# A change to a kernel

A Trainium2 kernel in raw Bass. Each change is traced through the code before it is run; then its result is given, and at the end why.

## The inputs

From the reference program:

~~~python
kernel_name = 'mk_xattn_ffn_d4_seqx_r8_913e8e'
~~~

The reference program's inputs, by name, type and shape:

~~~text
x: float32 [8, 256, 128]
ctx_1024: float32 [8, 64, 128]
L0_xattn_Wq: float32 [128, 128]
L0_xattn_Wkv: float32 [128, 16]
L0_xattn_Wo: float32 [128, 128]
L0_ffn_norm_g: float32 [128]
L0_ffn_norm_b: float32 [128]
L0_ffn_slot_g: float32 [128]
L0_ffn_slot_b: float32 [128]
L0_ffn_scale: float32 [1]
L0_ffn_slot_embeds: float32 [16, 64, 128]
L0_ffn_Wg: float32 [16, 128, 256]
L0_ffn_bg: float32 [16, 256]
L0_ffn_Wu: float32 [16, 128, 256]
L0_ffn_bu: float32 [16, 256]
L0_ffn_Wd: float32 [16, 256, 128]
L0_ffn_bd: float32 [16, 128]
L1_xattn_w_sim: float32 [384]
L1_xattn_b_sim: float32 [1]
L1_xattn_W_qv: float32 [512, 128]
L1_xattn_b_qv: float32 [128]
L1_ffn_gate_w: float32 [64, 128]
L1_ffn_gate_bias: float32 [64]
L1_ffn_Wg: float32 [64, 88, 128]
L1_ffn_Wu: float32 [64, 88, 128]
L1_ffn_Wd: float32 [64, 128, 88]
L1_ffn_Sg: float32 [176, 128]
L1_ffn_Su: float32 [176, 128]
L1_ffn_Sd: float32 [128, 176]
L2_xattn_Wq_w: float32 [128, 128]
L2_xattn_Wq_b: float32 [128]
L2_xattn_Wk_w: float32 [128, 128]
L2_xattn_Wk_b: float32 [128]
L2_xattn_Wv_w: float32 [128, 128]
L2_xattn_Wv_b: float32 [128]
L2_ffn_router_w: float32 [8, 128]
L2_ffn_w1: float32 [128, 1536]
L2_ffn_w2: float32 [1536, 128]
L3_xattn_Wk: float32 [128, 128]
L3_xattn_Wv: float32 [128, 128]
L3_xattn_bv: float32 [128]
L3_xattn_Wq: float32 [128, 128]
L3_xattn_bq: float32 [128]
L3_xattn_Wo: float32 [128, 128]
L3_xattn_bo: float32 [128]
L3_ffn_w1: float32 [512, 128]
L3_ffn_conv_w: float32 [512, 1, 3]
L3_ffn_conv_b: float32 [512]
L3_ffn_w2: float32 [128, 512]
~~~

## The kernel

This version passes the check below. Parts that the changes do not touch are left out, as marked.

~~~python
from contextlib import ExitStack
import concourse.bass as bass
from concourse import mybir
ALU = mybir.AluOpType
ACT = mybir.ActivationFunctionType
AX = mybir.AxisListType
F32 = mybir.dt.float32
BF16 = mybir.dt.bfloat16
F32R = mybir.dt.float32r
P = 128
B, N, D = 8, 256, 128
C = 64
T = B * N
NT = T // P
TB = N // P
NG = NT // 4
# ... lines 17 to 20 left out
E1, I1 = 64, 88
NC1 = E1 * I1 // P
G1 = 8
RG = 4
# ... lines 25 to 40 left out
def build_program(nc, A, out):
    with ExitStack() as ctx:
        def sb(name, shape, dt=F32):
            return ctx.enter_context(nc.sbuf_tensor(name, shape, dt))
        def sem(name):
            return ctx.enter_context(nc.semaphore(name))
        psum = ctx.enter_context(nc.psum_tensor("psum", [P, 8, 512], F32))
# ... lines 48 to 51 left out
        ident = sb("ident", [P, P])
# ... lines 53 to 78 left out
        gw1 = sb("gw1", [P, E1])
        gbias = sb("gbias", [P, E1])
# ... lines 81 to 100 left out
        with ExitStack() as first:
            egu = first.enter_context(nc.sbuf_tensor("egu", [P, 2, 2 * F0], F32))
            edn = first.enter_context(nc.sbuf_tensor("edn", [P, 2, F0], F32))
            tail = first.enter_context(nc.sbuf_tensor("tail", [P, TAIL], F32))
        w2r = sb("w2r", [P, 2, NC2, 2 * P], F32R)
        taken = [0]
        def carve(*shape, dt=F32):
            n = 1
            for k in shape:
                n *= k
            words = n if dt == F32 else (n + 1) // 2
            if taken[0] < ARENA < taken[0] + words:
                taken[0] = ARENA
            v = arena[:, taken[0]:taken[0] + words] if taken[0] < ARENA else tail[:, taken[0] - ARENA:taken[0] - ARENA + words]
            taken[0] += words
            assert taken[0] <= ARENA + TAIL, taken[0]
            if dt != F32:
                v = v.bitcast(dt)
            if len(shape) == 2:
                v = v.rearrange("p (a b) -> p a b", a=shape[0])
            elif len(shape) == 3:
                v = v.rearrange("p (a b c) -> p a b c", a=shape[0], b=shape[1])
            elif len(shape) == 4:
                v = v.rearrange("p (a b c d) -> p a b c d", a=shape[0], b=shape[1], c=shape[2])
            return v
# ... lines 126 to 144 left out
        taken[0] = 0
        PT = carve(NC0, T)
        eo_from = taken[0]
        slotsT = carve(E0, B, S0)
        taken[0] = eo_from
        eo = carve(NC0, B, D + 1)
        rinvA = carve(NT)
        at_experts = taken[0]
# ... lines 153 to 157 left out
        taken[0] = at_experts
# ... lines 159 to 164 left out
        taken[0] = at_experts + B * 2 * S0
# ... lines 166 to 168 left out
        taken[0] = 0
# ... lines 170 to 186 left out
        in_routing = taken[0]
        taken[0] = 0
        rwb = carve(RG, T)
        silS = carve(2 * NG, 512)
        taken[0] = max(taken[0], in_routing)
        sc1 = carve(NT, E1)
        sfc = carve(NT, E1)
        t1 = carve(NT, E1)
        t2 = carve(NT, E1)
        t3 = carve(NT, E1)
        gs = carve(NT, G1)
        gkeep = carve(NT, G1)
# ... lines 199 to 212 stand in the diff
        v2 = carve(B, D)
        s2 = carve(NT, C)
        e2 = carve(NT, C)
# ... lines 216 to 219 left out
        taken[0] = 0
# ... lines 221 to 231 left out
        taken[0] = 0
# ... lines 233 to 236 left out
        taken[0] = max(taken[0], 9776)
# ... lines 238 to 244 left out
        taken[0] = 24096
        sel2 = carve(2, P, dt=BF16)
        w2q = carve(NC3, D, dt=BF16)
        taken[0] = 8192
        convB = carve(3, HID3)
        taken[0] = 10464
        w3f = carve(3, HID3)
        taken[0] = 19432
        conv_bias = carve(HID3)
        taken[0] = 12000
# ... lines 255 to 277 left out
        wgu_hi = sem("wgu_hi")
        wgu_lo = sem("wgu_lo")
        wdn_hi = sem("wdn_hi")
# ... lines 281 to 287 stand in the diff
        ranking = sem("ranking")
        sgu_halves = sem("sgu_halves")
        rstd_three = sem("rstd_three")
# ... lines 291 to 355 left out
        qv_ready = sem("qv_ready")
        rl_mm = sem("rl_mm")
# ... lines 358 to 369 stand in the diff
        gate_ready = sem("gate_ready")
        up_ready = sem("up_ready")
# ... lines 372 to 404 left out
        gi_sb = sem("gi_sb")
        l2_ready = sem("l2_ready")
# ... lines 407 to 412 stand in the diff
            return (L == 0 and g > 0) or (L == 1 and g < NG - 1) or (L == 5 and g < 1) or (L in (4, 6) and g in (1, 3))
        STATS_BY_POOL = ((1, 0), (1, 1))
# ... lines 415 to 433 left out
        def sgu(half, w, c=None):
            at = slice(SH1 * I1 * w, SH1 * I1 * (w + 1)) if c is None else slice(SH1 * I1 * w + I1 * c, SH1 * I1 * w + I1 * (c + 1))
# ... lines 436 to 446 left out
        def twice(ap):
            return ap.rearrange("p (b j) -> p b j", j=C).unsqueeze(2).broadcast_to([P, ap.shape[1] // C, 2, C])
# ... lines 449 to 467 left out
        def _(sp):
            xt = A["x"].rearrange("(t p) d -> p t d", p=P)
            sp.dma_start(X[:, 0:4, :], xt[:, 0:4, :]).then_inc(x_in[0], 16)
            for dst, src in ((ctxT[:, :], A["ctxT"]), (wk0[:, :], A["wk0"])):
                sp.dma_start(dst, src).then_inc(w_k0, 16)
            sp.dma_start(wq0[:, :], A["wq0"]).then_inc(w_l0, 16)
            sp.dma_start(X[:, 4:8, :], xt[:, 4:8, :]).then_inc(x_in[1], 16)
            for dst, src in ((ctxTd, A["ctxTd"]), (wv0[:, :], A["wv0"])):
                sp.dma_start(dst, src).then_inc(w_l0, 16)
            for g in range(2, NG):
                sp.dma_start(X[:, 4 * g:4 * g + 4, :], xt[:, 4 * g:4 * g + 4, :]).then_inc(x_in[g], 16)
            for dst, src in ((slot_raw, A["slots"].rearrange("(t p) d -> p t d", p=P)), (cols[:, 0:NCOL], A["cols"]),
                             (scal[:, :], A["scal"].partition_broadcast(P)), (wo0[:, :], A["wo0"]), (ebias[:, :, :], A["ebias"]),
                             (rows[:, :, :], A["rows"].partition_broadcast(P))):
                sp.dma_start(dst, src).then_inc(w_slots, 16)
            for k in range(2):
                sp.dma_start(egu[:, k, :], A["egu"][k, :, :]).then_inc(egu_in[k], 16)
                sp.dma_start(edn[:, k, :], A["edn"][k, :, :]).then_inc(edn_in[k], 16)
            sp.dma_start(gbias[:, :], A["gbias"].partition_broadcast(P)).then_inc(w_rest, 16)
            for dst, name in ((wqv, "wqv"), (gw1, "gw1"), (sgT, "sgT"), (suT, "suT"), (sdT, "sdT"), (wq2, "wq2"), (wk2, "wk2"),
                              (wv2, "wv2"), (rw2, "rw2"), (wq3, "wq3"), (wk3, "wk3"), (wv3, "wv3"), (wo3, "wo3")):
                whole = dst[:, :, :] if len(A[name].shape) == 3 else dst[:, :]
                sp.dma_start(whole, A[name]).then_inc(w_rest, 16)
            def load_egu(e, k, free):
                sp.wait_ge(wgu_lo, free)
                sp.dma_start(egu[:, k, :], A["egu"][bass.ds(e, 1), :, :].rearrange("a p n -> (a p) n")).then_inc(egu_in[k], 16)
            def load_edn(e, k, free):
                sp.wait_ge(ed_ready, free)
                sp.dma_start(edn[:, k, :], A["edn"][bass.ds(e, 1), :, :].rearrange("a p n -> (a p) n")).then_inc(edn_in[k], 16)
# ... lines 497 to 499 left out
            sp.wait_ge(eg_ready, 1)
            sp.dma_start(w1f, A["w1f"]).then_inc(w_rest, 16)
            sp.dma_start(w2f, A["w2f"]).then_inc(w_rest, 16)
            with sp.Fori(1, E0 // 2 - 1) as i:
# ... lines 504 to 508 left out
            sp.wait_ge(x_done, 2 * NT)
            sp.dma_start(ctx_tok, A["ctx"].rearrange("(q p) d -> p q d", p=P)).then_inc(ctx_in, 16)
            def load_gu(c, k, free):
                sp.wait_ge(wgu_lo, free + STEPS0)
                sp.dma_start(w1gu(k), A["w1"][bass.ds(c, 1), :, 0:2 * P].rearrange("a p n -> (a p) n")).then_inc(egu_in[k], 16)
            def load_dn(c, k, free):
                sp.wait_ge(wdn_lo, free)
                sp.dma_start(w1dn(k), A["w1"][bass.ds(c, 1), :, 2 * P:3 * P].rearrange("a p n -> (a p) n")).then_inc(edn_in[k], 16)
            for k in range(2):
                load_gu(k, k, 0)
                load_dn(k, k, 0)
            def load_pair(i):
                for k in range(2):
                    load_gu(i * 2 + (k + 2), k, i * 2 + (k + 1))
                    load_dn(i * 2 + (k + 2), k, i * 2 + (k + 1))
# ... lines 524 to 535 stand in the diff
            with sp.Fori(1, NC1 // 2 - 1) as i:
                load_pair(i)
            sp.dma_start(w2all, A["w2"]).then_inc(w2_in, 16)
            sp.wait_ge(ctx_in, 16)
            sp.dma_start(ctx_twice.rearrange("p b j -> p (b j)"), A["ctxTd"]).then_inc(ctx_in, 16)
            ot = out.rearrange("(t p) d -> p t d", p=P)
            parts = ((0, 4), (4, 8), (8, 12), (12, 14), (14, 15), (15, 16))
            for a, b in parts:
                sp.wait_ge(x_done, 7 * NT + b)
                sp.dma_start(ot[:, a:b, :], X[:, a:b, :]).then_inc(out_done, 16)
            sp.wait_ge(out_done, 16 * len(parts))
        @block.gpsimd
        def _(pool):
            step = [0]
            def then(ins):
                step[0] += 1
                ins.then_inc(pool_step, 1)
                pool.wait_ge(pool_step, step[0])
# ... lines 554 to 557 left out
            then(pool.memset(ident[:, :], 0.0))
            pool.affine_select(out=ident[:, :], in_=ident[:, :], compare_op=ALU.not_equal, fill=1.0, base=0,
# ... lines 560 to 575 left out
            pool.tensor_copy(identb[:, :], ident[:, :])
            def ln_power(L, g):
                s = slice(4 * g, 4 * g + 4)
                if L in LAST_ALONE and g == NG - 1:
                    three = slice(NT - 4, NT - 1)
                    s = slice(NT - 1, NT)
# ... lines 582 to 586 left out
                if applied_by_act(L, g):
                    pool.tensor_tensor(stats[:, s, 0], wide(zero[:, :], 4), mv[:, s, 0], ALU.subtract)
# ... lines 589 to 595 left out
                if applied_behind(L, g):
# ... lines 597 to 601 left out
                    then(pool.tensor_tensor(xn[:, s, :], X[:, s, :], wide(mv[:, s, 0:1], 4, D), ALU.subtract))
                    pool.tensor_tensor(xn[:, s, :], xn[:, s, :], wide(rstd[:, s].unsqueeze(2), 4, D), ALU.mult).then_inc(ln_xn, 1)
# ... lines 604 to 606 left out
            def experts0_low():
                gate_up0_low(0, 0, 0)
                def shifted(b, j):
# ... lines 610 to 612 left out
                    pool.tensor_tensor(part, part, wide(shift_row(b).unsqueeze(1), 2, N), ALU.subtract).then_inc(pt_shifted, 1)
                def expert_pair(i, last=False):
                    for k in range(2):
                        for f in range(2):
# ... lines 617 to 619 left out
                            if later(i, 1):
# ... lines 621 to 637 left out
            def experts1_low():
                for m in range(2 * NG):
                    pool.wait_ge(sil_s, m + 1)
                    if m in (0, 3):
                        pool.wait_ge(ranking, 1 + m // 3)
                    pool.tensor_tensor(uS[0:I1, m, :], uS[0:I1, m, :], silS[0:I1, m, :], ALU.mult).then_inc(hs_done, 1)
# ... lines 644 to 660 stand in the diff
                        weights = not (last and ahead == RG)
                        if s % 4 == 1 and weights and (later(j, 1) or s > 1):
# ... lines 663 to 670 stand in the diff
                with pool.Fori(1, NC1 // RG - 1) as j:
                    chunk_group(j)
                chunk_group(NC1 // RG - 1, True)
# ... lines 674 to 677 left out
            def w2_low(part):
                c = slice(NC2 // 2 * part, NC2 // 2 * (part + 1))
# ... lines 680 to 684 left out
            def quantised_norm():
                def scaled(g):
                    s = slice(4 * g, 4 * g + 4)
                    pool.wait_ge(qi_done, 2 * g + 1)
                    pool.tensor_tensor(qa[:, s, :], xn[:, s, :], wide(qs3[:, s].unsqueeze(2), 4, D), ALU.mult).then_inc(ln_rstd, 1)
                for g in range(NG):
                    s = slice(4 * g, 4 * g + 4)
# ... lines 692 to 694 left out
                    then(pool.tensor_tensor(xn[:, s, :], X[:, s, :], wide(mv[:, s, 0:1], 4, D), ALU.subtract))
                    pool.tensor_tensor(xn[:, s, :], xn[:, s, :], wide(rstd[:, s].unsqueeze(2), 4, D), ALU.mult).then_inc(ln_xn, 1)
                    scaled(g)
            for L in range(LAYERS):
                if L == 7:
# ... lines 700 to 703 left out
                    pool.memset(share.bitcast(F32), 1.0 / C).then_inc(pool_made, 1)
                    quantised_norm()
                    continue
                if L == 0:
                    def keys(b):
                        pool.tensor_tensor(kbd[:, b], wide(krep[:, b * C:(b + 1) * C].unsqueeze(1), H0 // 2, C),
                                           wide(rowmask[:, :].unsqueeze(2), H0 // 2, C), ALU.mult).then_inc(kbd_done[1], 1)
# ... lines 711 to 728 left out
                    def token_norm(g):
                        s, half, sq = slice(4 * g, 4 * g + 4), slot_half[:, 0:4, :], slot_sq[:, 0:4, :]
# ... lines 731 to 734 left out
                        then(pool.tensor_tensor(xn[:, s, :], X[:, s, :], wide(mv[:, s, 0:1], 4, D), ALU.subtract))
# ... lines 736 to 740 left out
                        pool.tensor_tensor(xn[:, s, :], xn[:, s, :], wide(rstd[:, s].unsqueeze(2), 4, D), ALU.mult).then_inc(ln_xn, 1)
# ... lines 742 to 745 left out
                    then(pool.tensor_tensor(slot_n, slot_raw, wide(srstd[:, 2, :].unsqueeze(2), ES // P, D), ALU.subtract))
# ... lines 747 to 750 left out
                    pool.tensor_tensor(slot_n, slot_n, wide(srstd[:, 1, :].unsqueeze(2), ES // P, D), ALU.mult).then_inc(se_n, 1)
# ... lines 752 to 757 left out
                if L == 1:
                    for k in range(4 * B):
                        pool.wait_ge(brec_done, k + 1)
                        pool.tensor_tensor(qb[:, k % 4], qb[:, k % 4], wide(recB[:, k % 4].unsqueeze(2), 2, N), ALU.mult)\
# ... lines 762 to 766 left out
                    pool.memset(eo[:, :, :, D:D + 1], 1.0).then_inc(pool_made, 1)
                if L == 2:
                    pool.wait_ge(ln_xn, NG * 2 + NG)
                    pool.wait_ge(bt_norm, 1)
                    pool.tensor_tensor(X[:, :, :], X[:, :, :], wide(rows[:, ROW["qv1_b"], :].unsqueeze(1), NT, D), ALU.add)\
# ... lines 772 to 779 left out
                if L == 4:
# ... lines 781 to 788 left out
                    last.then_inc(pool_made, 1)
                    w2_low(0)
                if L == 5:
                    pool.wait_ge(ln_xn, NG * 5 + NG)
                    for g in range(NG):
                        r = slice(512 * g, 512 * g + 512)
                        pool.wait_ge(xh_hi, E0 + NG + g + 1)
                        pool.tensor_tensor(norm_half(g, 1), xnT[:, r], norm_half(g, 0).bitcast(F32), ALU.subtract).then_inc(xh_lo, 1)
                    pool.wait_ge(rw_done, NG + 1)
# ... lines 798 to 804 left out
        def _(act):
            def copy(dst, src):
                return act.activation(dst, src, ACT.Copy)
# ... lines 808 to 934 left out
            def expert_pair(i, last=False):
                for k in range(2):
                    for f in range(2):
                        n = i * 4 + (2 * k + f)
                        if f == 0:
                            if later(n, 1):
                                gate_up0_high(n + 1, i, k, 1)
                        elif k == 0:
                            gate_up0_high(n + 1, i, 1, 0)
                        elif not last:
# ... lines 945 to 948 left out
                        if f == 0 and later(i, 1):
                            eo_evac(i * 2 + (k - 2), k, i - 1 if k == 0 and later(i, 2) else None)
                        if f == 0 and k == 0 and later(i, 2):
# ... lines 952 to 999 left out
            def gate_up1_high(c, slot, loaded):
                act.wait_ge(egu_in[slot], loaded)
                if later(c, 2):
                    act.wait_ge(up_ready, c * NG - NG)
                copy(wgu[:, slot, 0, :], w1gu(slot)).then_inc(wgu_hi, 1)
            def down1_high(c, slot, loaded):
                act.wait_ge(edn_in[slot], loaded)
                if later(c, 2):
# ... lines 1008 to 1011 left out
            def routed1(hf):
                act.wait_ge(rl_mm, hf + 1)
                act.activation(sc1[:, 8 * hf:8 * hf + 8, :], bank(hf).rearrange("p (t e) -> p t e", e=E1), ACT.Sigmoid).then_inc(rl_sig, 1)
# ... lines 1015 to 1021 left out
            for g in range(NG):
                r = slice(512 * g, 512 * g + 512)
# ... lines 1024 to 1031 left out
            def silu1(n, k):
                act.wait_ge(gate_ready, n + 1)
                if later(n, 2):
                    act.wait_ge(prod_done, n - 1)
                act.activation(sil[:, k, :], bank(k), ACT.Silu).then_inc(nl_done, 1)
            def hidden1_high(n, s):
                act.wait_ge(hid_done, n + 1)
                if later(n, 4):
                    act.wait_ge(down_done, n - 3)
                copy(hh[:, s % 4, 0, :], h1[:, s % 2, :]).then_inc(hh_hi, 1)
            for m in range(2 * NG):
                act.wait_ge(sg_ready, m + 1)
                act.activation(silS[0:I1, m, :], psum[0:I1, 3 + m % 2, :], ACT.Silu)
                copy(uS[0:I1, m, :], psum[0:I1, 5 + m % 2, :]).then_inc(sil_s, 1)
                if m == 5:
                    gate_up1_high(1, 1, 8 * E0 + 16)
            silu1(0, 0)
            silu1(1, 1)
# ... lines 1050 to 1058 stand in the diff
            row_copy(0, 1)
            row_copy(0, 3)
            hidden1_high(0, 0)
            def chunk_group1(j, last=False):
                for s in range(4 * RG):
                    if later(j, 1) or s >= 2:
                        silu1(j * (4 * RG) + s, s % 2)
                    ahead = s // 4 + 1
                    weights = not (last and ahead == RG)
                    if not later(j, 1) and s == 2:
                        row_copy(1, 1)
                    if later(j, 1) or s > 1:
# ... lines 1071 to 1076 stand in the diff
                        down1_high(j * RG + ahead, ahead % 2, j * (8 * RG) + (8 * E0 + 16 * (ahead // 2) + 16))
            chunk_group1(0)
            with act.Fori(1, NC1 // RG - 1) as j:
                chunk_group1(j)
            chunk_group1(NC1 // RG - 1, True)
# ... lines 1082 to 1095 left out
            def w2_high(part):
                c = slice(NC2 // 4 * part, NC2 // 4 * (part + 1))
# ... lines 1098 to 1134 left out
            def tokens5(g):
                r = slice(512 * g, 512 * g + 512)
# ... lines 1137 to 1155 left out
            def hidden2_high(n):
                act.wait_ge(hid_done, DONE1 + n + 1)
                if n >= 4:
# ... lines 1159 to 1167 stand in the diff
            for q in range(NG):
                row2(NG + q)
                hidden2_high(q)
# ... lines 1171 to 1219 left out
            def integers_in(u):
                q, ks = STEPS3[u]
                c = slice(NC3 * ks[0], NC3 * (ks[-1] + 1))
# ... lines 1223 to 1266 left out
        def _(dve):
            step = [0]
            def then(ins):
                step[0] += 1
                ins.then_inc(dve_step, 1)
                dve.wait_ge(dve_step, step[0])
            def ln_stats(L, g):
# ... lines 1274 to 1287 left out
                s = slice(4 * g, 4 * g + 4)
# ... lines 1289 to 1348 left out
            def token_scales(g):
# ... lines 1350 to 1353 left out
                dve.reciprocal(qs3[:, r], rs3[:, r]).then_inc(qi_done, 1)
# ... lines 1355 to 1367 left out
            dve.tensor_tensor(kbd[:, 0], wide(krep[:, 0:C].unsqueeze(1), H0 // 2, C),
                              wide(rowmask[:, :].unsqueeze(2), H0 // 2, C), ALU.mult).then_inc(kbd_done[0], 1)
# ... lines 1370 to 1380 left out
            for t in range(NT + 3):
                if t < NT:
# ... lines 1383 to 1387 left out
                    dve.tensor_tensor(simS[:, t % 2], sim, wide(mx0[:, t % 2, :].unsqueeze(2), H0, C), ALU.subtract).then_inc(sim_used, 1)
# ... lines 1389 to 1403 left out
            def brec(k):
# ... lines 1405 to 1407 left out
                dve.reciprocal(recB[:, k % 4, :], sumB[:, k % 4, :]).then_inc(brec_done, 1)
# ... lines 1409 to 1451 left out
            def expert_pair(i, last=False):
                for k in range(2):
                    for f in range(2):
# ... lines 1455 to 1462 left out
                        if f == 0 and k == 0 and later(i, 2):
# ... lines 1464 to 1481 left out
            def weight_scales():
                dve.wait_ge(wsum_mm, 1)
                then(dve.tensor_scalar(wm, psum[:, 1, 0:2], 1.0 / (D * HID3), 1e-5, ALU.mult, ALU.max))
                dve.reciprocal(wr, wm).then_inc(wq_done, 1)
            def integer_weights(part):
# ... lines 1487 to 1490 left out
                elif part < 4:
                    dve.wait_ge(wq_done, k + 2)
                    dve.tensor_scalar(both[k], both[k], MAGIC + 1.0, MAGIC - 1.0, ALU.min, ALU.max).then_inc(wq_done, 1)
                elif part == 4:
# ... lines 1495 to 1503 left out
            for t in range(NT):
# ... lines 1505 to 1507 left out
                then(dve.reciprocal(rinvA[:, t:t + 1], psum[:, 2 + t % 4, D:D + 1]))
# ... lines 1509 to 1517 left out
            for hf in range(2):
                r = slice(8 * hf, 8 * hf + 8)
# ... lines 1520 to 1524 left out
                dve.tensor_tensor(s1[:, r, :], sim, wide(mx1[:, r].unsqueeze(2), 8, C), ALU.subtract).then_inc(sim_sub, 1)
            for hf in range(2):
                r = slice(8 * hf, 8 * hf + 8)
                dve.wait_ge(sim_exp, hf + 1)
                then(dve.tensor_reduce(den1[:, r], e1[:, r, :], AX.X, ALU.add))
                then(dve.reciprocal(rden1[:, r], den1[:, r]))
                dve.tensor_tensor(e1n[:, r, :], e1[:, r, :], wide(rden1[:, r].unsqueeze(2), 8, C), ALU.mult).then_inc(e1_norm, 1)
# ... lines 1532 to 1535 left out
            then(dve.reciprocal(bsm[0:B, 2:3], bsm[0:B, 1:2]))
# ... lines 1537 to 1553 left out
            def routing():
                for hf in range(2):
                    r = slice(8 * hf, 8 * hf + 8)
                    dve.wait_ge(rl_sig, hf + 1)
                    last = dve.tensor_tensor(sfc[:, r, :], sc1[:, r, :], wide(gbias[:, :].unsqueeze(1), 8, E1), ALU.add)
# ... lines 1559 to 1562 left out
                tmp = t3.rearrange("p t (g j) -> p (t g) j", j=8)
# ... lines 1564 to 1566 left out
                for k in (2, 1):
                    x0, x1, y = slice(at, at + k), slice(at + k, at + 2 * k), slice(at + 2 * k, at + 3 * k)
# ... lines 1569 to 1582 left out
                dve.scalar_tensor_tensor(t1.rearrange("p t (g j) -> p (t g) j", j=8),
                                         wide(gkeep.rearrange("p t g -> p (t g)").unsqueeze(2), NT * G1, 8), -3.0e38,
# ... lines 1585 to 1589 left out
                for t in range(NT):
                    last = dve.match_replace(t2[:, t, :], top8[:, t, :], t1[:, t, :], -3.0e38)
                then(last)
# ... lines 1593 to 1602 stand in the diff
            def row_copy(e, q):
                dve.wait_ge(rb_mm, e * NG + q + 1)
                dve.tensor_copy(rwb[:, e, 512 * q:512 * q + 512], bank(4 + q)).then_inc(rb_sb[1], 1)
            def hidden1(n, s):
                k, own = s % 2, slice(512 * (s % 4), 512 * (s % 4) + 512)
# ... lines 1608 to 1611 left out
                if later(n, 2):
                    dve.wait_ge(hh_hi, n - 1)
                    dve.wait_ge(hh_lo, n - 1)
                dve.tensor_tensor(h1[:, k, :], bank(2 + k), rwb[:, s // 4, own], ALU.mult).then_inc(hid_done, 1)
            for s in range(4 * RG):
# ... lines 1617 to 1628 stand in the diff
            with dve.Fori(1, NC1 // RG - 1) as j:
                for s in range(4 * RG):
                    hidden1(j * (4 * RG) + s, s)
            for s in range(4 * RG):
                hidden1(UNITS1 - 4 * RG + s, s)
# ... lines 1634 to 1636 left out
            def softmax(n, hf):
                r = slice(8 * hf, 8 * hf + 8)
# ... lines 1639 to 1641 left out
                dve.tensor_tensor(s2[:, r, :], sim, wide(mx2[:, r].unsqueeze(2), 8, C), ALU.subtract).then_inc(sim_sub, 1)
            def denominators(n, hf):
                r = slice(8 * hf, 8 * hf + 8)
                dve.wait_ge(sim_exp, 2 * n + hf + 3)
                then(dve.tensor_reduce(den2[:, r], e2[:, r, :], AX.X, ALU.add))
                then(dve.reciprocal(rden2[:, r], den2[:, r]))
# ... lines 1648 to 1661 left out
            def two_best(hf):
                ts, r = range(8 * hf, 8 * hf + 8), slice(8 * hf, 8 * hf + 8)
# ... lines 1664 to 1676 left out
            then(dve.reciprocal(rs2[:, 1, :], rs2[:, 0, :]))
            then(dve.tensor_tensor(cw2, rest2, pr2, ALU.mult))
            then(dve.tensor_tensor(cw2, cw2, wide(rs2[:, 1, :].unsqueeze(2), NT, E2), ALU.mult))
            then(dve.tensor_copy(cpk[:, :, 0:E2], cw2))
            then(dve.tensor_tensor(cw2, cw2, cpk[:, :, 0:E2], ALU.subtract))
# ... lines 1682 to 1699 stand in the diff
                dve.scalar_tensor_tensor(v2w[:, n % 3, :], bank(q), 0.0, cB[:, 0 if n < 4 * NG else 1, 512 * q:512 * q + 512], ALU.max, ALU.mult)\
                    .then_inc(prod_done, 1)
            def hidden2(n):
# ... lines 1703 to 1734 left out
            def quant_scale(u):
                q, ks = STEPS3[u]
                r = slice(2 * q + ks[0], 2 * q + ks[-1] + 1)
# ... lines 1738 to 1740 left out
                dve.reciprocal(qs4[:, r], am4[:, r]).then_inc(qs4_done, 1)
# ... lines 1742 to 1785 left out
        def _(pe):
# ... lines 1787 to 1792 left out
            def busy(k, n):
                for _ in range(n):
                    mm(psum[:, k, 0:P], ident[:, :], ident[:, :])
            def ln_transpose(L, g):
# ... lines 1797 to 1808 left out
                for j in range(4):
                    last = pe.transpose(psum[:, into, P * j:P * j + P], xn[:, 4 * g + j, :], ident[:, :])
# ... lines 1811 to 1814 left out
            def token_rows(g):
                pe.wait_ge(ln_xn, g + 1)
                for j in range(4):
                    last = pe.transpose(psum[:, 4, P * j:P * j + P], xn[:, 4 * g + j, :], ident[:, :])
# ... lines 1819 to 2027 left out
            pe.wait_ge(pool_made, 1)
# ... lines 2029 to 2052 left out
            def sim_T(q):
                pe.wait_ge(simT_sb, q + 2)
                for a in range(TB):
                    last = pe.transpose(psum[:, 2 + q // 2, 256 * (q % 2) + P * a:256 * (q % 2) + P * a + P],
                                        simT[:, q, P * a:P * a + P], ident[:, :])
# ... lines 2058 to 2071 left out
            for a in range(TB):
                last = pe.transpose(psum[0:B, 7, P * a:P * a + P], mx1b[:, B * a:B * a + B], ident[:, :])
            last.then_inc(bt_tp, 1)
            for u in range(NT // 2):
# ... lines 2076 to 2078 left out
                last = pe.transpose(psum[:, 4 + u // 4, P * (u % 4):P * (u % 4) + P],
                                    e1n[:, 2 * u:2 * u + 2, :].rearrange("p r j -> p (r j)"), ident[:, :])
# ... lines 2081 to 2083 left out
            for a in range(TB):
                last = pe.transpose(psum[:, 7, 256 + B * a:256 + B * a + B], btn[0:B, P * a:P * a + P], ident[0:B, 0:B])
            last.then_inc(bt_tp, 1)
            def attended(b):
                q, r = b // 2, b % 2
                pe.wait_ge(aT_sb, q // 2 + 1)
                own = slice(C * r, C * r + C)
# ... lines 2091 to 2109 left out
            def routing_logits(g):
                pe.wait_ge(ln_xnT, 3 * NG + g + 1)
                for t in range(4 * g, 4 * g + 4):
                    last = mm(psum[:, t // 8, E1 * (t % 8):E1 * (t % 8) + E1], xnT[:, P * t:P * t + P], gw1[:, :])
# ... lines 2114 to 2152 left out
            def gate_up1(n, s, slot):
                q, k = s % 4, s % 2
                if later(n, 2):
                    pe.wait_ge(nl_done, n - 1)
                product(bank(k), lambda h: wgu[:, slot, h, 0:P], lambda h: norm_half(q, h)).then_inc(gate_ready, 1)
                if later(n, 2):
# ... lines 2159 to 2166 left out
            def shared_down(g):
                pe.wait_ge(hs_done, 2 * g + 2)
                if g:
                    pe.wait_ge(sil_s, 2 * NG if g > 1 else 2 * NG - 1)
                for j in range(4):
                    for c in range(SH1):
                        last = mm(psum[:, SD_BANKS[g], P * j:P * j + P], uS[0:I1, 2 * g + c, P * j:P * j + P], sdT[:, c, :], c == 0, c == SH1 - 1)
                last.then_inc(sd_ready, 1)
# ... lines 2175 to 2191 stand in the diff
                    slot = s // 4 % 2
                    if s % 4 == 0:
                        pe.wait_ge(wgu_lo, j * RG + (s // 4 + 1) + STEPS0)
                    if first and s == 1:
                        pe.wait_ge(sil_s, 2 * NG - 1)
                    if not first or s:
                        gate_up1(j * (4 * RG) + s, s, slot)
                    if first and s < 3:
                        if s == 1:
                            for g in range(NG):
                                shared_down(g)
# ... lines 2203 to 2215 stand in the diff
            pe.wait_ge(rl_sig, 2)
            pe.wait_ge(wgu_lo, 1 + STEPS0)
            gate_up1(0, 0, 0)
# ... lines 2219 to 2221 left out
            with pe.Fori(1, NC1 // RG - 1) as j:
                chunk_group1(j)
            chunk_group1(NC1 // RG - 1, False, True)
            def outputs1_T(g):
# ... lines 2226 to 2230 left out
                for j in range(4):
                    last = pe.transpose(psum[:, g, P * j:P * j + P], oT[:, 512 * g + P * j:512 * g + P * j + P], ident[:, :])
# ... lines 2233 to 2245 left out
            def values_row(into, row):
                mm(bank(into).rearrange("p (b d) -> p b d", d=D), ones[0:1, :],
                   rows[0:1, ROW[row], :].unsqueeze(1).broadcast_to([1, B // 2, D]), True, False)
# ... lines 2249 to 2256 left out
            def pairs_T(n, hf):
                pe.wait_ge(sim_exp, 2 * n + hf + 3)
                for b in range(4 * hf, 4 * hf + 4):
                    last = pe.transpose(psum[:, PAIRS_T[n] + hf, P * (b % 4):P * (b % 4) + P],
                                        e2[:, TB * b:TB * b + TB, :].rearrange("p r j -> p (r j)"), ident[:, :])
                last.then_inc(e2_tp, 1)
            def attend(n, L, t, vals):
                b, own = t // TB, slice(C * (t % TB), C * (t % TB) + C)
# ... lines 2265 to 2335 left out
                    pe.wait_ge(v2_sb, 3)
                product(bank(q), lambda h: w2part(h, c, 0), lambda h: norm_half(q, h)).then_inc(up_ready, 1)
# ... lines 2338 to 2344 stand in the diff
                pe.wait_ge(hh_lo, DONE1 + n + 1)
                mm(bank(4 + q), w2part(0, c, 1), hh[:, n % 4, 1, :], False, c == NC2 - 1).then_inc(down_done, 1)
            def combine_rows2():
                pe.wait_ge(rw_done, NG + 1)
                for q in range(2):
                    half = bank(4 + 3 * q).bitcast(BF16)
                    for j in range(8):
# ... lines 2352 to 2364 stand in the diff
                for j in range(4):
                    last = pe.transpose(psum[:, g, P * j:P * j + P], o2T[:, 512 * g + P * j:512 * g + P * j + P], ident[:, :])
# ... lines 2367 to 2399 left out
            def tokens_T(g):
# ... lines 2401 to 2405 left out
                for j in range(4):
                    last = pe.transpose(psum[:, 2 + g % 2, P * j:P * j + P], qa[:, 4 * g + j, :], ident[:, :])
# ... lines 2408 to 2421 left out
            def integers_T(u):
# ... lines 2423 to 2426 left out
                elif u and u not in STEP_BANKS:
# ... lines 2428 to 2449 left out
            busy(0, 14)
            tokens_T(0)
# ... lines 2452 to 2458 stand in the diff
                if turn == 1:
                    pe.wait_ge(x_done, 7 * NT)
# ... lines 2461 to 2479 left out
def kernel(**inputs):
# ... lines 2481 to 2496 left out
    def spread(a):
        return a.reshape(RG, 16, I1 // 8, 8, D).transpose(2, 0, 1, 3, 4).reshape(NC1, P, D)
# ... lines 2499 to 2551 left out
~~~

## The check

Each version is built for the chip and then run in the instruction-level simulator with its race detector on. The run must end, and the outputs must be finite and agree with the reference within bounds. A version can fail by a data race, a semaphore race, a deadlock, NaN or inf, wrong values, a read of memory that it has not written, or a refusal by the build. The simulator fills memory that was never written with NaN and refuses most reads of bytes that still belong to an earlier tile.

## Change 1, to the kernel above

~~~diff
--- before.py
+++ after.py
@@ -199,14 +199,13 @@
         topg = carve(NT, 8)
         top8 = carve(NT, 8)
         rsum1 = carve(2, NT)
-        rw = carve(2, NT, E1)[:, 0]
+        taken[0] += 2 * NT * E1
         oT = carve(T)
         sil = carve(2, 512)
         h1 = carve(2, 512)
         taken[0] = ARENA
         uS = carve(2 * NG, 512)
-        rw8 = silS.rearrange("p q (t m) -> p q t m", t=4)
-        rwf = uS[:, 0:NG, :].rearrange("p q n -> p (q n)")
+        rw8 = [a.rearrange("p q (t m) -> p q t m", t=4) for a in (silS, uS)]
         taken[0] = 0
         k2T = carve(B * C)
         kq2 = carve(B * C)
@@ -281,7 +280,6 @@
         wdn_lo = sem("wdn_lo")
         hh_hi = sem("hh_hi")
         hh_lo = sem("hh_lo")
-        rwb_in = [sem("rwb_third"), sem("rwb_fourth")]
         x_done = sem("x_done")
         ln_var = sem("ln_var")
         var_three = sem("var_three")
@@ -358,12 +356,13 @@
         rl_sig = sem("rl_sig")
         rw_done = sem("rw_done")
         rw_tp = sem("rw_tp")
+        rw_scale = sem("rw_scale")
         rw_sb = [sem("rw_sb_dve"), sem("rw_sb_act")]
         sg_ready = sem("sg_ready")
         sil_s = sem("sil_s")
         hs_done = sem("hs_done")
         sd_ready = sem("sd_ready")
-        sd_sb = sem("sd_then_rwf_sb")
+        sd_sb = sem("sd_sb")
         rb_mm = sem("rb_mm")
         rb_sb = [sem("rb_sb_act"), sem("rb_sb_dve")]
         pool_made = sem("pool_made")
@@ -407,6 +406,11 @@
         block = ctx.enter_context(nc.Block())
         def wide(ap, *shape):
             return ap.broadcast_to([P, *shape])
+        def repeated_weights(engine, e, q):
+            r = slice(4 * q, 4 * q + 4)
+            return engine.tensor_tensor(rw8[e // 2][:, e % 2 * NG + q].rearrange("p t (e i) -> p t e i", i=8),
+                                        wide(t3[:, r, 16 * e:16 * e + 16].unsqueeze(3), 4, 16, 8),
+                                        wide(rsum1[:, 1, r].unsqueeze(2).unsqueeze(3), 4, 16, 8), ALU.mult)
         def later(step, k):
             return not isinstance(step, int) or step >= k
         def applied_behind(L, g):
@@ -524,12 +528,7 @@
             load_gu(2, 0, 1)
             load_dn(2, 0, 1)
             load_gu(3, 1, 2)
-            sp.wait_ge(sd_sb, 2 * NG)
-            for e in range(2, RG):
-                for i in range(8):
-                    sp.dma_start(rwb[i:P:8, e, :], rwf[16 * e:16 * e + 16, :]).then_inc(rwb_in[e - 2], 16)
-                if e == 2:
-                    load_dn(3, 1, 2)
+            load_dn(3, 1, 2)
             sp.wait_ge(hid_done, 1)
             sp.dma_start(convB, A["conv"][0:3].partition_broadcast(P)).then_inc(conv_in, 16)
             sp.dma_start(conv_bias, A["conv"][3].partition_broadcast(P)).then_inc(conv_in, 16)
@@ -644,17 +643,17 @@
                     if m == 5:
                         gate_up1_low(1, 1)
                 pool.wait_ge(hs_done, 2 * NG)
-                for k in range(2 * NG):
-                    e, q = k // NG, k % NG
-                    pool.wait_ge(rw_done, q + 1)
-                    pool.tensor_copy(rw8[:, k].rearrange("p t (e i) -> p t e i", i=8),
-                                     wide(rw[:, 4 * q:4 * q + 4, 16 * e:16 * e + 16].unsqueeze(3), 4, 16, 8)).then_inc(pool_made, 1)
+                pool.wait_ge(rw_scale, 1)
+                def repeated(e):
+                    if e == 2:
+                        pool.wait_ge(sd_ready, NG)
+                    for q in range(NG):
+                        repeated_weights(pool, e, q).then_inc(pool_made, 1)
+                repeated(1)
                 def add_shared(g):
                     pool.wait_ge(sd_sb, g + 1)
                     r = slice(4 * g, 4 * g + 4)
                     pool.tensor_tensor(X[:, r, :], X[:, r, :], oT[:, 512 * g:512 * g + 512].rearrange("p (t d) -> p t d", t=4), ALU.add)
-                add_shared(0)
-                add_shared(1)
                 def chunk_group(j, last=False):
                     for s in range(4 * RG):
                         ahead = s // 4 + 1
@@ -663,8 +662,12 @@
                             gate_up1_low(j * RG + ahead, ahead % 2)
                         if later(j, 1) or s:
                             hidden1_low(j * (4 * RG) + (s - 1), s - 1)
-                        if not later(j, 1) and s in (1, 2):
-                            add_shared(s + 1)
+                        if not later(j, 1) and s == 1:
+                            repeated(2)
+                        if not later(j, 1) and s == 2:
+                            repeated(3)
+                        if not later(j, 1) and 4 <= s < 4 + NG:
+                            add_shared(s - 4)
                         if s % 4 == 3 and weights:
                             down1_low(j * RG + ahead, ahead % 2)
                 chunk_group(0)
@@ -1050,9 +1053,6 @@
             for g in range(NG):
                 act.wait_ge(sd_ready, g + 1)
                 copy(oT[:, 512 * g:512 * g + 512], bank(SD_BANKS[g])).then_inc(sd_sb, 1)
-            for q in range(NG):
-                act.wait_ge(rw_tp, q + 1)
-                copy(rwf[0:E1, 512 * q:512 * q + 512], psum[0:E1, 4 + q, :]).then_inc(sd_sb, 1)
             def row_copy(e, q):
                 act.wait_ge(rb_mm, e * NG + q + 1)
                 copy(rwb[:, e, 512 * q:512 * q + 512], bank(4 + q)).then_inc(rb_sb[0], 1)
@@ -1071,6 +1071,10 @@
                         hidden1_high(j * (4 * RG) + (s - 1), s - 1)
                     if not later(j, 1) and s == 2:
                         row_copy(1, 3)
+                    if not later(j, 1) and s == 3:
+                        for r in (2, 3):
+                            row_copy(r, 1)
+                            row_copy(r, 3)
                     if s % 4 == 0 and weights and (later(j, 1) or s):
                         gate_up1_high(j * RG + ahead, ahead % 2, j * (8 * RG) + (8 * E0 + 16 * (ahead // 2) + 16))
                     if s % 4 == 2 and weights:
@@ -1159,9 +1163,9 @@
                     act.wait_ge(down_done, DONE1 + n - 3)
                 copy(hh[:, n % 4, 0, :], h2[:, n % 2, :]).then_inc(hh_hi, 1)
             def row2(k):
-                act.wait_ge(rb_mm, 2 * NG + k + 1)
+                act.wait_ge(rb_mm, 4 * NG + k + 1)
                 copy(cB[:, k // NG, 512 * (k % NG):512 * (k % NG) + 512], bank(4 + k % NG)).then_inc(rb_sb[0], 1)
-            act.wait_ge(rw_tp, NG + 2)
+            act.wait_ge(rw_tp, 2)
             copy(cT[0:3 * E2, 1024:2048], bank(7).bitcast(BF16)[0:3 * E2, :]).then_inc(rw_sb[1], 1)
             for k in range(1, NG):
                 row2(k)
@@ -1593,10 +1597,11 @@
                 then(dve.scalar_tensor_tensor(t3, t2, -3.0e38, sc1, ALU.is_equal, ALU.mult))
                 then(dve.tensor_reduce(rsum1[:, 0, :], t3, AX.X, ALU.add))
                 then(dve.tensor_scalar(rsum1[:, 0, :], rsum1[:, 0, :], 1e-20, 0.4, ALU.add, ALU.mult))
-                then(dve.reciprocal(rsum1[:, 1, :], rsum1[:, 0, :]))
+                dve.reciprocal(rsum1[:, 1, :], rsum1[:, 0, :]).then_inc(rw_scale, 1)
+                dve.wait_ge(rw_scale, 1)
+                dve.wait_ge(hs_done, 2 * NG)
                 for q in range(NG):
-                    r = slice(4 * q, 4 * q + 4)
-                    dve.tensor_tensor(rw[:, r, :], t3[:, r, :], wide(rsum1[:, 1, r].unsqueeze(2), 4, E1), ALU.mult).then_inc(rw_done, 1)
+                    repeated_weights(dve, 0, q).then_inc(rw_done, 1)
             norm_low(3, 2)
             norm_low(3, 3)
             routing()
@@ -1617,12 +1622,10 @@
                 if s < 2:
                     row_copy(0, 2 * s)
                 if s == 2:
-                    row_copy(1, 0)
-                    row_copy(1, 2)
-                if s < 2 * NG:
-                    dve.wait_ge(rb_sb[1 - s % 2], s // 2 + 1)
-                elif s % NG == 0:
-                    dve.wait_ge(rwb_in[s // NG - 2], 16 * 8)
+                    for e in range(1, RG):
+                        row_copy(e, 0)
+                        row_copy(e, 2)
+                dve.wait_ge(rb_sb[1 - s % 2], s // 2 + 1)
                 hidden1(s, s)
                 if s >= 4 and s % 2 == 0 and s < 14:
                     integer_weights(s // 2 - 2)
@@ -1682,18 +1685,18 @@
             then(dve.tensor_copy(cpk[:, :, E2:2 * E2], cw2))
             then(dve.tensor_tensor(cw2, cw2, cpk[:, :, E2:2 * E2], ALU.subtract))
             dve.tensor_copy(cpk[:, :, 2 * E2:3 * E2], cw2).then_inc(rw_done, 1)
-            dve.wait_ge(rw_tp, NG + 1)
+            dve.wait_ge(rw_tp, 1)
             dve.tensor_copy(cT[0:3 * E2, 0:1024], bank(4).bitcast(BF16)[0:3 * E2, :]).then_inc(rw_sb[0], 1)
-            dve.wait_ge(rb_mm, 2 * NG + 1)
+            dve.wait_ge(rb_mm, 4 * NG + 1)
             dve.tensor_copy(cB[:, 0, 0:512], bank(4)).then_inc(rb_sb[1], 1)
             def weighted2(n):
                 dve.wait_ge(up_ready, DONE1 + n + 1)
                 if n == 0:
-                    dve.wait_ge(rb_sb[1], NG + 1)
+                    dve.wait_ge(rb_sb[1], 2 * NG + 1)
                 elif n < NG:
-                    dve.wait_ge(rb_sb[0], NG + n)
+                    dve.wait_ge(rb_sb[0], 2 * NG + n)
                 elif n == 4 * NG:
-                    dve.wait_ge(rb_sb[0], 3 * NG - 1)
+                    dve.wait_ge(rb_sb[0], 4 * NG - 1)
                 if n >= 3:
                     dve.wait_ge(hid_done, DONE1 + n - 2)
                 q = n % NG
@@ -2175,17 +2178,15 @@
             def routing_rows():
                 for q in range(NG):
                     pe.wait_ge(sd_sb, SD_BANKS.index(4 + q) + 1)
-                    pe.wait_ge(rw_done, q + 1)
-                    for j in range(4):
-                        last = pe.transpose(psum[0:E1, 4 + q, P * j:P * j + P], rw[:, 4 * q + j, :], ident[:, :])
-                    last.then_inc(rw_tp, 1)
-                for q in range(NG):
-                    pe.wait_ge(sd_sb, NG + q + 1)
                     spread_turn(0, q)
             def spread_turn(e, q):
-                pe.wait_ge(pool_made, 1 + e * NG + q + 1)
+                if e:
+                    pe.wait_ge(pool_made, 1 + (e - 1) * NG + q + 1)
+                    pe.wait_ge(rb_sb[1 - q % 2], 2 * (e - 1) + q // 2 + 1)
+                else:
+                    pe.wait_ge(rw_done, q + 1)
                 for j in range(4):
-                    last = pe.transpose(psum[:, 4 + q, P * j:P * j + P], rw8[:, e * NG + q, j, :], ident[:, :])
+                    last = pe.transpose(psum[:, 4 + q, P * j:P * j + P], rw8[e // 2][:, e % 2 * NG + q, j, :], ident[:, :])
                 last.then_inc(rb_mm, 1)
             def chunk_group1(j, first=False, last=False):
                 for s in range(4 * RG):
@@ -2203,13 +2204,15 @@
                             routing_rows()
                         if s == 2:
                             for q in range(NG):
-                                pe.wait_ge(rb_sb[1 - q % 2], q // 2 + 1)
                                 spread_turn(1, q)
                         continue
+                    if first and s == 3:
+                        for k in range(2 * NG, 4 * NG):
+                            spread_turn(k // NG, k % NG)
                     if s % 4 == 3:
                         pe.wait_ge(wdn_lo, j * RG + (s // 4 + 1))
                     if first and s < 3 + NG:
-                        pe.wait_ge(rb_sb[s % 2], 2 + (s - 3) // 2 + 1)
+                        pe.wait_ge(rb_sb[s % 2], 6 + (s - 3) // 2 + 1)
                     down1(j * (4 * RG) + (s - 3), s - 3, slot if s % 4 == 3 else 1 - slot, first and s < 7, last and s == 4 * RG - 1)
             pe.wait_ge(xh_lo, NG + E0)
             shared_gate_up(1)
@@ -2338,7 +2341,7 @@
             def down2(n):
                 c, q = n // NG, n % NG
                 if n < NG:
-                    pe.wait_ge(rb_sb[0], 2 * NG + n)
+                    pe.wait_ge(rb_sb[0], 3 * NG + n)
                 pe.wait_ge(hh_hi, DONE1 + n + 1)
                 mm(bank(4 + q), w2part(1, c, 1), hh[:, n % 4, 0, :], c == 0, False)
                 mm(bank(4 + q), w2part(0, c, 1), hh[:, n % 4, 0, :], False, False)
@@ -2352,13 +2355,13 @@
                         last = pe.transpose(half[0:3 * E2, P * j:P * j + P], cpk[:, 8 * q + j, :], identb[:, :])
                     last.then_inc(rw_tp, 1)
                 busy(6, 2)
-                pe.wait_ge(pool_made, 2 * NG + 2)
+                pe.wait_ge(pool_made, 3 * NG + 2)
                 for k in range(2 * NG):
                     e, q = k // NG, k % NG
                     if k in (0, 2):
                         pe.wait_ge(rw_sb[k // 2], 1)
                     if e:
-                        pe.wait_ge(rb_sb[q == 0], NG + 1 if q == 0 else NG + q)
+                        pe.wait_ge(rb_sb[q == 0], 2 * NG + 1 if q == 0 else 2 * NG + q)
                     mm(bank(4 + q), sel2[0:3 * E2, e, :], cT[0:3 * E2, 512 * q:512 * q + 512]).then_inc(rb_mm, 1)
             def outputs2_T(g):
                 pe.wait_ge(o2_sb, g + 1)
@@ -2452,7 +2455,7 @@
             for t in range(12, NT):
                 attend(1, 6, t, vo3)
             busy(0, 2)
-            pe.wait_ge(pool_made, 2 * NG + 3)
+            pe.wait_ge(pool_made, 3 * NG + 3)
             pe.wait_ge(w3_lo, 3)
             pe.wait_ge(cb_lo, 1)
             for turn in range(PAIRS):
~~~

### Trace

1. Diff, in order.
- Carves: `rw` becomes a bare skip of the same size. `rw8` becomes the pair (silS, uS), and `rwf` goes.
- Semaphores: `rwb_in` is removed, `rw_scale` is added, and `sd_sb` is renamed.
- `repeated_weights(engine, e, q)` is new: t3 times rsum1 into an rw8 block.
- SP: the 16 DMAs into rwb and their `sd_sb` wait are removed. `load_dn(3, 1, 2)` stays.
- Pool: experts 1, 2, 3 are expanded (12 `pool_made` increments instead of 8). `add_shared` moves to s = 4..7.
- ACT: the rwf copies are removed, and rows 2 and 3 (odd quarters) are copied at s == 3.
- DVE: expert 0 is expanded with `rw_done`. At s == 2 the even quarters of rows 1..3 are copied.
- PE: the `rw` transposes are removed. `spread_turn` for e = 2, 3 is issued at s == 3.
- Layer 5 and later: counts on rb_mm, rb_sb, rw_tp and pool_made are shifted.

2. Constants: NT = 16, NG = 4, RG = 4. rwb takes words 0..8191. silS takes 8192..12287 and uS is at ARENA; each is [P, 8, 512]. Each block of 512 words splits as 4 × 128 = 4 × 16 × 8. t3's slice is [P, 4, 16] broadcast over 8, and rsum1's is [P, 4] broadcast over 16 × 8. The shapes match in all three operands, with three free dimensions. All are SBUF, so Pool may use them; `oT` and `h1` keep their places because the skip equals 2·16·64 words.

3. Does expert 0 on DVE overwrite silS too early? Pool reads silS in `uS * silS`, each multiply incrementing `hs_done` to 8. DVE waits `hs_done, 2 * NG` first. Expert 1 is written by Pool after its own wait for 8. Both are ordered.

4. Are t3 and rsum1 ready for Pool? t3 is written under `then` on DVE. The reciprocal increments `rw_scale`, and both Pool and DVE wait for 1. That single increment is the only one shown, so no other can meet the wait.

5. Expert 2 goes into uS, which PE reads in `shared_down`. Pool waits `sd_ready, NG` = 4, one increment per g, the fourth after the last matmul. uS is free by then.

6. convB is loaded at word 8192, over silS. With the rwb DMAs gone, what still holds it back? `load_dn(3, 1, 2)` waits wdn_lo ≥ 2. Pool's `down1_low(1, 1)` comes at s = 3 behind `hidden1_low(2, 2)`, whose own lines are left out; it would need the third hidden unit. DVE issues that unit only after `row_copy(3, 2)`, which needs rb_mm ≥ 15, so the silS blocks would already have been transposed.

7. rb_sb counts in DVE's main loop: unit s needs row s // 4, quarter s % 4, by `rb_sb[1 - s % 2] >= s // 2 + 1`. For s = 0, DVE's copy 1 is (0,0). For s = 5, ACT's copy 3 is (1,1). For s = 15, ACT's copy 8 is (3,3). The numbering agrees with both engines' copy order.

8. Next the order in which the new row copies and spreads are issued.
- PE: (0,0..3) in `routing_rows` at s = 1, (1,0..3) at s = 2, then at s = 3 `gate_up1(3)` and (2,0)..(3,3) in order. rb_mm is 4, 8, 12, 16 after each expert.
- DVE: (0,0), unit 0; (0,2), unit 1; then (1,0), (1,2), (2,0), (2,2), (3,0), (3,2), then unit 2.
- ACT: (0,1), (0,3), `hidden1_high(0, 0)`; at s = 2 `silu1(2)`, (1,1), `hidden1_high(1)`, (1,3), a weight copy; at s = 3 `silu1(3)`, `hidden1_high(2, 2)`, then (2,1), (2,3), (3,1), (3,3).

9. Run the first experts. Spread (1,1) needs `rb_sb[0] >= 1`, ACT's (0,1): early, fine. Spread (1,3) needs 2, ACT's (0,3): fine. `hidden1_high(1)` needs hid_done 2, from DVE's unit 1, which is ahead of the big copy block: fine.

10. Run e = 2. (2,0) needs `rb_sb[1] >= 3`, DVE's (1,0). (2,1) needs `rb_sb[0] >= 3`, ACT's (1,1). (2,2) needs rb_sb[1] ≥ 4, DVE's (1,2). (2,3) needs rb_sb[0] ≥ 4, ACT's (1,3) at s = 2. All are reachable, so rb_mm gets to 12. DVE copies (2,0) at rb_mm 9 and (2,2) at 11.

11. Run e = 3. (3,0) needs rb_sb[1] ≥ 5, DVE's (2,0): met, rb_mm = 13. (3,1) waits `pe.wait_ge(rb_sb[1 - q % 2], 2 * (e - 1) + q // 2 + 1)` = rb_sb[0] ≥ 5. ACT has made four copies; its fifth is (2,1).

12. Can ACT reach (2,1)? Before it at s = 3 stands `hidden1_high(j * (4 * RG) + (s - 1), s - 1)` = `hidden1_high(2, 2)`, whose first line is `act.wait_ge(hid_done, n + 1)`, hid_done ≥ 3. The third increment is DVE's `hidden1(2, 2)`.

13. Can DVE reach `hidden1(2, 2)`? Before it in the loop body at s == 2 stands `row_copy(3, 2)`: `dve.wait_ge(rb_mm, e * NG + q + 1)` = 3·4 + 2 + 1 = 15. rb_mm is 13, since (3,1) and (3,2) are still to come, both behind PE's wait of step 11. PE issues matmuls in program order, and the sequencer sits on the wait.

14. Might another increment break the cycle? rb_sb[0] is otherwise raised only by `row2` in layer 5, later on ACT. Its shifted count `2 * NG + n` counts exactly eight ACT row copies before it. hid_done's base is zero, because unit 0 waits for 1, and rb_mm's base is zero by `row_copy(0, 0)` waiting for 1. The omitted lines of `hidden1` come after the blocked DVE wait and so cannot help.

15. In the version before, DVE at s == 2 needed only rb_mm 7. PE's (1,1) and (1,2) needed only ACT's (0,1) and DVE's (0,2), both copied before `hidden1_high(2, 2)`. The chain was open there. The new loop `for e in range(1, RG)` on DVE together with ACT's copies behind `hidden1_high(2, 2)` closes it.

16. Remaining places: pool_made before layer 5 grows from 1 + 8 to 1 + 12, and the later waits move from 2·NG to 3·NG. rw_tp loses four, and its waits drop to 1 and 2. `down1`'s bank waits use 6 + (s − 3) // 2 + 1 = 7, 7, 8, 8 for s = 3..6, the copies of row 3. These counts are consistent.

17. Weighing: no race or illegal operand shows in the printed lines ahead of this point. The cycle PE (3,1) → ACT (2,1) → DVE unit 2 → PE (3,2) rests on program order and exact counts, so it would hold on every schedule. The forecast is a hang in the first chunk group of the routed experts of layer 3.

Verdict before the run: it deadlocks (chance of passing: 3 in 100).

### Result

The version deadlocked.

~~~text
DeadlockException: Deadlock detected!
simulate(): machine quiescent with 31 timeline(s) still parked — deadlock:
  core 0 I-158: parked on SemWait { wait: SyncWait { sync_type: semaphore, id: 124, ant_name: Some("wdn_lo"), wait_mode: sem_ge_imm, wait_value: Some(2), wait_reg: None }, receive_overhead_ns: 0 }
  core 0 I-1839: parked on SemWait { wait: SyncWait { sync_type: semaphore, id: 222, ant_name: Some("hid_done"), wait_mode: sem_ge_imm, wait_value: Some(3), wait_reg: None }, receive_overhead_ns: 8 }
  core 0 I-3887: parked on SemWait { wait: SyncWait { sync_type: semaphore, id: 214, ant_name: Some("rb_mm"), wait_mode: sem_ge_imm, wait_value: Some(15), wait_reg: None }, receive_overhead_ns: 7 }
  core 0 I-660: parked on SemWait { wait: SyncWait { sync_type: semaphore, id: 125, ant_name: Some("hh_hi"), wait_mode: sem_ge_imm, wait_value: Some(3), wait_reg: None }, receive_overhead_ns: 35 }
[cut]
~~~

## Trying a fix

Steps 11 to 13 found this cycle: rb_mm 15 is DVE's `row_copy(3, 2)`, hid_done 3 is ACT's `hidden1_high(2, 2)`; wdn_lo 2 and hh_hi 3 follow. The list is cut. ACT's copies of rows 2 and 3 must precede that wait; joining its s == 2 block suffices.

~~~diff
--- before.py
+++ after.py
@@ -1072,5 +1072,4 @@
                     if not later(j, 1) and s == 2:
                         row_copy(1, 3)
-                    if not later(j, 1) and s == 3:
                         for r in (2, 3):
                             row_copy(r, 1)
~~~

ACT's fifth copy now needs only rb_mm 10, so PE's (3,1) gets rb_sb[0] at 5 and DVE reaches unit 2. Copy order and counts stay. ACT now holds `silu1(3, 1)` and a weight copy behind rb_mm 16; PE's spreads need neither in printed lines, and Pool expands expert 3 before its s == 3. The left-out waits in `gate_up1`, and later buffer reuse over uS and t3, remain the risk. Chance of passing: 83 in 100.

The patched version passed the check.

The pass confirms that the ring is broken; the patched version was not run on a chip. The patch cures the order and keeps the whole change. The try's "must" is too strict: of ACT's four copies only (2,1) has to precede the wait. PE's (3,1) needs that copy, and (3,2), on which DVE's `row_copy(3, 2)` waits, needs of the row copies only DVE's (2,2) besides those in PE's own order. On ACT, `down1_high(1, 1, …)` and `silu1(3, 1)` now stand behind all four copies, though the ring never ran through them. That the parked wdn_lo and hh_hi "follow" rests partly on left-out lines of Pool's `hidden1_low` and `down1_low`.

## Why change 1 failed

The rule comes from the code: each queue stops at its wait, so a copy that frees a PSUM bank must not stand behind work that waits, directly or through other queues, for that bank's next use. Before the change, DMAs filled rows 2 and 3 of `rwb`, and no ACT copy of those rows sat behind a hidden unit. A chip would hang too (not run), since engines there synchronize only through semaphores.

The trace in hindsight. The forecast was right, and steps 11 to 13 decided it: the run parked on the very hid_done and rb_mm counts they derive. PE's own wait of step 11 is not in the printed part of the list. Step 6 rested partly on left-out lines of Pool's hidden unit and said so; the parked wdn_lo agrees with its reading. The result settles step 14's doubt whether another increment could break the ring. Step 16 is one short on pool_made before layer 5: the `last.then_inc(pool_made, 1)` under `if L == 4:` comes on top of 1 + 8 and 1 + 12, which is why the waits read `2 * NG + 2` and `3 * NG + 2`; the shift of four stands. The patched version keeps the shifted counts checked in steps 7 and 16, and it passed the check.

To carry over. When one engine's copies are batched ahead of a compute unit, follow the PSUM bank handoffs through every engine: check that no copy freeing a bank for the batch is placed, on another queue, behind a wait for that same compute unit.
